# A change to a kernel

A Trainium2 kernel in raw Bass. Each change is traced through the code before it is run; then its result is given, and at the end why.

## The inputs

From the reference program:

~~~python
kernel_name = 'mk_cond_resid_d2_seqx_r4_6ac598'
_drawn_inputs = setup_inputs
def setup_inputs(seed: int=0):
    np.random.seed(seed)
    _w = jnp.asarray
    def _rec_inputs():
        import jax
        import jax.numpy as jnp
        _rk = jax.random.key(seed)
        x = 7.22e-05 + 1 * jax.random.normal(jax.random.fold_in(_rk, 1), (16, 256, 512), jnp.float32)
        _lenS = 256 - jax.random.randint(jax.random.fold_in(_rk, 7), (16,), 0, max(1, 256 // 4) + 1, jnp.int32)
        _lenS2 = 256 - jax.random.randint(jax.random.fold_in(_rk, 8), (16,), 0, max(1, 256 // 4) + 1, jnp.int32)
        cond_2048 = jax.random.bernoulli(jax.random.fold_in(_rk, 11), 0.5063, (16, 512)).astype(jnp.float32)
        return (x, cond_2048)
    x, cond_2048 = _rec_inputs()
    def _L0_cond_setup():
        import jax, jax.numpy as jnp
        import numpy as np
        NH = 8
        NEG = -1e+30
        key = jax.random.key(seed)
        k1, k2, k3, k4 = jax.random.split(key, 4)
        B, D, T = (4, 256, 512)
        x = jax.random.normal(k1, (B, D, T), dtype=jnp.float32)
        mask = jax.random.randint(k2, (B, T), 0, 2).astype(jnp.float32)
        lim = float(np.sqrt(6.0 / (D + D)))
        Wq = jax.random.uniform(k3, (D, D), dtype=jnp.float32, minval=-lim, maxval=lim)
        Wo = jax.random.uniform(k4, (D, D), dtype=jnp.float32, minval=-lim, maxval=lim)
        return {'x': x, 'mask': mask, 'Wq': Wq, 'Wo': Wo}
    _L0_cond_all = _L0_cond_setup()
    _L0_cond_in = {k: v for k, v in _L0_cond_all.items() if k in ('Wq', 'Wo')}
    del _L0_cond_all
    def _L1_cond_setup():
        import jax, jax.numpy as jnp
        import numpy as np
        B, T, D = (16, 128, 512)
        key = jax.random.key(seed)
        k0, k1, k2, k3 = jax.random.split(key, 4)
        scale = 1.0 / np.sqrt(D)
        return {'initial_state': jax.random.normal(k0, (B, D), jnp.float32), 'inputs': jax.random.normal(k1, (B, T, D), jnp.float32), 'W_ih': jax.random.normal(k2, (D, 3 * D), jnp.float32) * scale, 'W_hh': jax.random.normal(k3, (D, 3 * D), jnp.float32) * scale, 'b_ih': jnp.zeros((3 * D,), jnp.float32), 'b_hh': jnp.zeros((3 * D,), jnp.float32)}
    _L1_cond_all = _L1_cond_setup()
    _L1_cond_in = {k: v for k, v in _L1_cond_all.items() if k in ('W_ih', 'W_hh', 'b_ih', 'b_hh')}
    del _L1_cond_all
    return {'x': x, 'cond_2048': cond_2048, 'L0_cond_Wq': _L0_cond_in['Wq'], 'L0_cond_Wo': _L0_cond_in['Wo'], 'L1_cond_W_ih': _L1_cond_in['W_ih'], 'L1_cond_W_hh': _L1_cond_in['W_hh'], 'L1_cond_b_ih': _L1_cond_in['b_ih'], 'L1_cond_b_hh': _L1_cond_in['b_hh']}
def setup_inputs(seed=0):
    import zlib
    import numpy as np
    out = dict(_drawn_inputs(seed))
    spreads = {'L1_cond_b_ih': (0.0, 0.1), 'L1_cond_b_hh': (0.0, 0.1)}
    factors = {}
    for name, (base, spread) in spreads.items():
        noise = np.random.default_rng([zlib.crc32(name.encode()), seed]).standard_normal(out[name].shape)
        drawn = base * np.exp(spread * noise) if base else spread * noise
        out[name] = jnp.asarray(drawn.astype(out[name].dtype))
    for name, factor in factors.items():
        out[name] = (out[name] * factor).astype(out[name].dtype)
    return out
~~~

## The kernel

This version passes the check below. Lines that stand in the diff are not repeated here, as marked.

~~~python
from contextlib import ExitStack
import concourse.bass as bass
from concourse import mybir
F32 = mybir.dt.float32
BF16 = mybir.dt.bfloat16
ALU = mybir.AluOpType
ACT = mybir.ActivationFunctionType
AX = mybir.AxisListType
P = 128
B = 16
D = 256
T = 512
NH = 8
DK = D // NH
HG = P // DK
NG = NH // HG
GROUPS = B * NG
KT = T // P
TILES = KT * HG
# ... lines 20 to 25 stand in the diff
CHUNKS = D // CH
CB = CH * B
FILL = 7
EVAC = [3, 5, 7]
GATES = 3
STACKED = 16 * (12 + 2)
PLACED = 16 * 2
# ... lines 33 to 41 stand in the diff
        return ctx.enter_context(nc.psum_tensor(name, [P, 512], F32))
    def sem(name):
        return ctx.enter_context(nc.semaphore(name))
    wq = sb("wq", [P, NG, D])
    wo = sb("wo", [P, NG, D])
    x_proj = sb("x_proj", [P, NG, T])
    x_res = sb("x_res", [P, NG, T])
    mask_cols = sb("mask_cols", [P, T])
    mask_rows = sb("mask_rows", [B, T])
    live = sb("live", [B, T], BF16)
    dead = sb("dead", [B, T], BF16)
    q_all = sb("q_all", [P, T])
    q_live = sb("q_live", [P, T])
    q_rest = sb("q_rest", [P, T])
# ... lines 56 to 65 stand in the diff
    diag = sb("diag", [HG * KT, KT, P])
    max_rows = sb("max_rows", [HG * KT, KT, P])
    max_hi = sb("max_hi", [HG * KT, KT, P], BF16)
    max_lo = sb("max_lo", [HG * KT, KT, P], BF16)
    ones = sb("ones", [P, DK])
    sums = sb("sums", [P, T])
    raw = sb("raw", [P, T])
    inv_sum = sb("inv_sum", [P, T])
    context = [sb(f"context_{g}", [P, T]) for g in range(NG)]
    peek = [ps(f"peek_{i}") for i in range(2)]
    score = [ps(f"score_{i}") for i in range(2)]
    pv = ps("pv")
    psum_p = ps("psum_p")
    small = ps("small")
    final = ps("final")
    const_in, x_in, mask_in, xres_in = sem("const_in"), sem("x_in"), sem("mask_in"), sem("xres_in")
    mrow_in, live_made, dead_made, mrow_out = sem("mrow_in"), sem("live_made"), sem("dead_made"), sem("mrow_out")
    ones_made = sem("ones_made")
    q_done, q_copied, q_masked = sem("q_done"), sem("q_copied"), sem("q_masked")
    hi_made, rest_made, mid_made, lo_made, rest2_made = (sem("hi_made"), sem("rest_made"), sem("mid_made"),
                                                         sem("lo_made"), sem("rest2_made"))
    stacked = sem("stacked")
    v_turned, v_copied = sem("v_turned"), sem("v_copied")
    peek_done, peek_used = sem("peek_done"), sem("peek_used")
    max_turned, max_spread, maxhi_made, maxlo_made, max_in = (sem("max_turned"), sem("max_spread"),
                                                              sem("maxhi_made"), sem("maxlo_made"), sem("max_in"))
    score_done, probs_made = sem("score_done"), sem("probs_made")
    round_done, inv_made, context_made = sem("round_done"), sem("inv_made"), sem("context_made")
# ... lines 94 to 131 stand in the diff
                (q_mid, mid_made, ((keys1, 1), (qrys1, 2), (keys2, 1), (qrys2, 1))),
                (q_lo, lo_made, ((keys1, 3), (qrys2, 0))),
# ... lines 134 to 174 stand in the diff
        pool.wait_ge(live_made, 1)
# ... lines 176 to 230 stand in the diff
        dve.wait_ge(mrow_in, 16)
        dve.tensor_copy(live[:, :], mask_rows[:, :]).then_inc(live_made, 1)
# ... lines 233 to 351 stand in the diff
                    for g in range(NG):
# ... lines 353 to 390 stand in the diff
    cond = sb("cond", [P, P])
    xc = [sb(f"xc_{c}", [P, KF, CB]) for c in range(2)]
    gi = [sb(f"gi_{c}", [P, GATES, KF, CH, B]) for c in range(2)]
    sum_r, sum_n, sum_z = sb("sum_r", [P, P]), sb("sum_n", [P, P]), sb("sum_z", [P, P])
    cond_turned = sb("cond_turned", [P, P])
    r_pre, r_gate, hn, rhn, n_pre, n_gate, z_pre, z_gate, diff, zdiff = (
        sb(name, [P, KF, B]) for name in ("r_pre", "r_gate", "hn", "rhn", "n_pre", "n_gate",
                                          "z_pre", "z_gate", "diff", "zdiff"))
    y = sb("y", [P, KF, CB])
    y_rows = sb("y_rows", [P, T])
    rn = ps("rn")
# ... lines 402 to 407 stand in the diff
    xc_made, gi_summed, gi_made = sem("xc_made"), sem("gi_summed"), sem("gi_made")
    rn_done, z_done, r_turned, n_turned, z_turned = (
        sem("rn_done"), sem("z_done"), sem("r_turned"), sem("n_turned"), sem("z_turned"))
    rpre_made, hn_made, r_made, rhn_made, npre_made, n_made = (
        sem("rpre_made"), sem("hn_made"), sem("r_made"), sem("rhn_made"), sem("npre_made"), sem("n_made"))
    zpre_made, z_made, diff_made, zdiff_made = sem("zpre_made"), sem("z_made"), sem("diff_made"), sem("zdiff_made")
    y_made, y_done, y_copied, y_out = sem("y_made"), sem("y_done"), sem("y_copied"), sem("y_out")
    out_d = io["out"].rearrange("b t f -> t b f")
    block = ctx.enter_context(nc.Block())
    def chunked(eng, chunk):
        chunk(0, 0)
        chunk(1, 1)
        with eng.Fori(1, CHUNKS // 2 - 1) as pair:
            chunk(2 * pair, 0)
            chunk(2 * pair + 1, 1)
        chunk(CHUNKS - 2, 0)
        chunk(CHUNKS - 1, 1)
    def is_first(c):
        return isinstance(c, int) and c == 0
    def is_last(c):
        return isinstance(c, int) and c == CHUNKS - 1
    def batches(sums):
        return sums[:, :].rearrange("p (k b) -> p k b", k=KF)[:, :, 0:B]
    def old_state(side, s):
        if s:
            return state[side][:, :, s - 1, :]
# ... lines 434 to 439 stand in the diff
            sp.wait_ge(y_copied, c + 1)
            sp.dma_start(out_d[bass.ds(c * CH, CH), :, :], y_rows[:, :]).then_inc(y_out, 16)
        chunked(sp, chunk)
        sp.wait_ge(y_out, 16 * CHUNKS)
    @block.gpsimd
    def _(pool):
        pool.memset(cond[:, :], 0.0).then_inc(zeroed, 1)
        pool.wait_ge(zeroed, 1)
        for k in range(KF):
            pool.dma_start(cond[DK * k:DK * k + B, :],
                           io["mask"].rearrange("b (k j u) -> b k j u", k=KF, j=KF)[:, :, k, :]).then_inc(cond_in, 16)
        def fetch(c, side):
            pool.tensor_copy(xc[side][:, :, :].rearrange("p k (t b) -> p k t b", t=CH),
                             xT[:, :, bass.ds(c * CH, CH), :]).then_inc(xc_made, 1)
        fetch(0, 0)
        def chunk(c, side):
            if not is_last(c):
                wait(pool, gi_made, GATES * c)
                wait(pool, y_made, c)
                fetch(c + 1, 1 - side)
            pool.wait_ge(state_made, c * CH + CH + 1)
            pool.wait_ge(xc_made, c + 1)
            wait(pool, y_done, c)
            pool.tensor_tensor(y[:, :, :], state[side][:, :, :, :].rearrange("p k s b -> p k (s b)"),
                               xc[side][:, :, :], ALU.add).then_inc(y_made, 1)
        chunked(pool, chunk)
    @block.scalar
    def _(act):
        def copy_y(c):
            act.wait_ge(y_done, c + 1)
            wait(act, y_out, 16 * c)
            act.activation(y_rows[:, :], y_turned[:, :], ACT.Copy).then_inc(y_copied, 1)
        def chunk(c, side):
            for s in range(CH):
                t = c * CH + s
                act.wait_ge(rpre_made, t + 1)
                act.activation(r_gate[:, :, :], r_pre[:, :, :], ACT.Sigmoid).then_inc(r_made, 1)
                act.wait_ge(npre_made, t + 1)
                act.activation(n_gate[:, :, :], n_pre[:, :, :], ACT.Tanh).then_inc(n_made, 1)
                act.wait_ge(zpre_made, t + 1)
                act.activation(z_gate[:, :, :], z_pre[:, :, :], ACT.Sigmoid).then_inc(z_made, 1)
                if s == 2 and not is_first(c):
                    copy_y(c - 1)
        chunked(act, chunk)
        copy_y(CHUNKS - 1)
    @block.vector
    def _(dve):
        dve.memset(rn[:, :], 0.0).then_inc(psum_zeroed, 1)
        dve.memset(z[:, :], 0.0).then_inc(psum_zeroed, 1)
        dve.wait_ge(b_in, 32)
        dve.tensor_tensor(bias_i[:, 0:2 * KF], bias_i[:, 0:2 * KF], bias_h[:, 0:2 * KF],
                          ALU.add).then_inc(b_made, 1)
        dve.wait_ge(cond_in, 16 * KF)
        dve.transpose(cond_turned[:, :], cond[:, :]).then_inc(h0_turned, 1)
        dve.wait_ge(h0_turned, 1)
        dve.tensor_copy(state[1][:, :, CH - 1, :], batches(cond_turned)).then_inc(state_made, 1)
        dve.wait_ge(b_made, 1)
        def bias(vec, q, shape):
            return vec[:, KF * q:KF * q + KF].rearrange("p (k o) -> p k o", o=1).to_broadcast(shape)
        def gates(c, side, q):
            dve.wait_ge(gi_summed, GATES * c + q + 1)
            dve.tensor_tensor(gi[side][:, q, :, :, :].rearrange("p k s b -> p k (s b)"),
                              gi_sum[q][:, :].rearrange("p (k n) -> p k n", k=KF),
                              bias(bias_i, q, [P, KF, CB]), ALU.add).then_inc(gi_made, 1)
        for q in range(GATES):
            gates(0, 0, q)
        def chunk(c, side):
            for s in range(CH):
                t = c * CH + s
                if s == 0:
                    dve.wait_ge(gi_made, GATES * c + GATES)
                    if not isinstance(c, int) or c >= 2:
# ... lines 512 to 521 stand in the diff
                dve.wait_ge(hn_made, t + 1)
                dve.wait_ge(r_made, t + 1)
                dve.tensor_tensor(rhn[:, :, :], r_gate[:, :, :], hn[:, :, :], ALU.mult).then_inc(rhn_made, 1)
                dve.wait_ge(rhn_made, t + 1)
                dve.tensor_tensor(n_pre[:, :, :], rhn[:, :, :], gi[side][:, 2, :, s, :],
                                  ALU.add).then_inc(npre_made, 1)
                dve.wait_ge(z_done, t + 1)
                dve.transpose(sum_z[:, :], z[:, 0:P]).then_inc(z_turned, 1)
                dve.wait_ge(z_turned, t + 1)
                dve.tensor_tensor(z_pre[:, :, :], batches(sum_z), gi[side][:, 1, :, s, :],
                                  ALU.add).then_inc(zpre_made, 1)
                dve.wait_ge(n_made, t + 1)
                dve.tensor_tensor(diff[:, :, :], old_state(side, s), n_gate[:, :, :],
                                  ALU.subtract).then_inc(diff_made, 1)
                dve.wait_ge(diff_made, t + 1)
                dve.wait_ge(z_made, t + 1)
                dve.tensor_tensor(zdiff[:, :, :], z_gate[:, :, :], diff[:, :, :], ALU.mult).then_inc(zdiff_made, 1)
                dve.wait_ge(zdiff_made, t + 1)
                dve.tensor_tensor(state[side][:, :, s, :], n_gate[:, :, :], zdiff[:, :, :],
                                  ALU.add).then_inc(state_made, 1)
                if s in EVAC and not is_last(c):
                    gates(c + 1, 1 - side, EVAC.index(s))
# ... lines 544 to 550 stand in the diff
                q, m, k = f // (KF * KF), f // KF % KF, f % KF
                if f == 0:
                    pe.wait_ge(xc_made, c + 1)
                if m == 0 and k == 0:
                    wait(pe, gi_made, GATES * (c - 1) + q + 1)
                at = T * q + P * m
                mm = pe.matmul(gi_sum[q][:, P * m:P * m + P], wih[:, k, at:at + P], xc[side][:, k, :],
                               start=(k == 0), stop=(k == KF - 1))
                if m == KF - 1 and k == KF - 1:
                    mm.then_inc(gi_summed, 1)
        def turn_y(c):
            pe.wait_ge(y_made, c + 1)
            wait(pe, y_copied, c)
            for k in range(KF):
# ... lines 565 to 570 stand in the diff
                               whh[:, k, j, first:last], start=(k == 0), stop=(k == KF - 1))
            return mm
        def chunk(c, side):
            for s in range(CH):
                t = c * CH + s
                done = FILL * max(s - 1, 0)
                pe.wait_ge(state_made, t + 1)
                for k in range(KF):
                    mm = recur(rn, side, s, k, 0, 2 * P)
                mm.then_inc(rn_done, 1)
                for k in range(KF):
                    mm = recur(z, side, s, k, 2 * P, 3 * P)
                mm.then_inc(z_done, 1)
                if s == 1 and not is_first(c):
                    turn_y(c - 1)
                if s and not is_last(c):
                    gate_sums(c + 1, 1 - side, done, done + FILL)
        chunked(pe, chunk)
        turn_y(CHUNKS - 1)
def build(nc, io):
# ... lines 591 to 603 stand in the diff
    from concourse.bass_utils import run_bass_kernel_spmd
    w_hh = np.asarray(L1_cond_W_hh).reshape(T, GATES, KF, KF, DK)[:, [0, 2, 1]]
    arrays = {
        "x": x,
        "mask": cond_2048,
        "wq": np.asarray(L0_cond_Wq).T.reshape(D, NG, HG, DK).transpose(0, 1, 3, 2).reshape(D, D),
        "wo": np.asarray(L0_cond_Wo).T,
        "wih": L1_cond_W_ih,
        "whh": w_hh.transpose(0, 3, 1, 2, 4).reshape(T, GATES * T),
        "b_ih": np.asarray(L1_cond_b_ih).reshape(GATES * KF, P).T,
        "b_hh": np.asarray(L1_cond_b_hh).reshape(GATES * KF, P).T,
        "ident": np.eye(P, dtype=np.float32),
        "diag": -np.kron(np.eye(KT, dtype=np.float32), np.ones((HG, P), np.float32)),
    }
    arrays = {name: np.ascontiguousarray(a) for name, a in arrays.items()}
    nc = bacc.Bacc("TRN2", target_bir_lowering=False, num_devices=1)
    io = {name: nc.dram_tensor("in_" + name, a.shape, F32, kind="ExternalInput").ap() for name, a in arrays.items()}
    io["out"] = nc.dram_tensor("out_0", (B, D, T), F32, kind="ExternalOutput").ap()
    io["live"] = nc.dram_tensor("live_rows", (B, T), BF16, kind="Internal").ap()
    io["dead"] = nc.dram_tensor("dead_rows", (B, T), BF16, kind="Internal").ap()
    build(nc, io)
    result = run_bass_kernel_spmd(nc, [{"in_" + name: a for name, a in arrays.items()}], core_ids=[0])
    return result.results[0]["out_0"]
~~~

## The check

Each version is built for the chip and then run in the instruction-level simulator with its race detector on. The run must end, and the outputs must be finite and agree with the reference within bounds. A version can fail by a data race, a semaphore race, a deadlock, NaN or inf, wrong values, a read of memory that it has not written, or a refusal by the build. The simulator fills memory that was never written with NaN and refuses most reads of bytes that still belong to an earlier tile.

## Change 1, to the kernel above

~~~diff
--- before.py
+++ after.py
@@ -20,6 +20,8 @@
 BIG = 1e30
 SCALE = DK ** -0.5
 PASS2 = 2 * DK + 2 * KT + 1
+RING = 6
+PEEKS = [0, 5, 10, 16, 16]
 P_RING = 2
 KF = T // P
 CH = 8
@@ -33,9 +35,22 @@
 def wait(eng, sem, value):
     if not isinstance(value, int) or value > 0:
         eng.wait_ge(sem, value)
+class Group:
+    def __init__(self, turn, c):
+        self.turn, self.c = turn, c
+        self.n = c if isinstance(turn, int) else turn * RING + c
+        self.batch = c // NG if isinstance(turn, int) else turn * (RING // NG) + c // NG
+        self.half, self.third = c % NG, c % 3
+    @property
+    def exists(self):
+        return not isinstance(self.n, int) or 0 <= self.n < GROUPS
+    def shift(self, k):
+        return Group(self.turn, self.c + k)
+    def is_at(self, n):
+        return isinstance(self.n, int) and self.n == n
 def early(eng, value):
     return value if isinstance(value, int) else eng.compute_val(value)
-def attention(nc, ctx, io, xT, ident, whh, wih, w_in):
+def attention(nc, ctx, io, xT, ident, wih, w_in):
     def sb(name, shape, dt=F32):
         return ctx.enter_context(nc.sbuf_tensor(name, shape, dt))
     def ps(name):
@@ -56,10 +71,10 @@
     q_hi = sb("q_hi", [P, T], BF16)
     q_mid = sb("q_mid", [P, T], BF16)
     q_lo = sb("q_lo", [P, T], BF16)
-    keys1 = [sb(f"keys1_{p}", [P, HG, T], BF16) for p in range(2)]
-    qrys1 = [sb(f"qrys1_{p}", [P, HG, T], BF16) for p in range(2)]
-    keys2 = [sb(f"keys2_{p}", [P, HG, T], BF16) for p in range(2)]
-    qrys2 = [sb(f"qrys2_{p}", [P, HG, T], BF16) for p in range(2)]
+    keys1 = [sb(f"keys1_{p}", [P, HG, T], BF16) for p in range(3)]
+    qrys1 = [sb(f"qrys1_{p}", [P, HG, T], BF16) for p in range(3)]
+    keys2 = [sb(f"keys2_{p}", [P, HG, T], BF16) for p in range(3)]
+    qrys2 = [sb(f"qrys2_{p}", [P, HG, T], BF16) for p in range(3)]
     vals = [sb(f"vals_{p}", [P, KT, P]) for p in range(2)]
     probs = sb("probs", [P, P_RING, HG, T])
     row_max = sb("row_max", [P, HG * KT])
@@ -94,38 +109,28 @@
     sums_copied = sem("sums_copied")
     final_done, final_used = sem("final_done"), sem("final_used")
     x_d = io["x"].rearrange("b (g p) t -> b p g t", p=P)
-    def next_group(b, g, n=1):
-        return (b, g + n) if g + n < NG else (b + (g + n) // NG, (g + n) % NG)
-    def exists(b):
-        return not isinstance(b, int) or 0 <= b < B
-    def number(b, g):
-        return b * NG + g
     block = ctx.enter_context(nc.Block())
     def staged(eng, stage):
-        stage(-1, 0)
-        stage(-1, 1)
-        stage(0, 0)
-        stage(0, 1)
-        with eng.Fori(1, B - 1) as b:
-            for g in range(NG):
-                stage(b, g)
-        stage(B - 1, 0)
-        stage(B - 1, 1)
-        stage(B, 0)
+        for c in range(-2, RING):
+            stage(Group(0, c))
+        with eng.Fori(1, GROUPS // RING) as turn:
+            for c in range(RING):
+                stage(Group(turn, c))
+        for c in range(GROUPS // RING * RING, GROUPS + 2):
+            stage(Group(0, c))
+    def finished(G):
+        return G.shift(-NG) if G.half == NG - 1 else None
     @block.sync
     def _(sp):
         sp.dma_start(wq[:, :, :], io["wq"].rearrange("(g p) n -> p g n", p=P)).then_inc(const_in, 16)
-        sp.dma_start(wo[:, :, :], io["wo"].rearrange("(g p) n -> p g n", p=P)).then_inc(const_in, 16)
-        sp.dma_start(ident[:, :], io["ident"]).then_inc(const_in, 16)
-        sp.dma_start(diag[:, :, :], io["diag"].rearrange("r (a c) -> r a c", a=KT)).then_inc(const_in, 16)
-        def load_x(b):
-            wait(sp, q_done, number(b, 0))
-            sp.dma_start(x_proj[:, :, :], x_d[b]).then_inc(x_in, 16)
-            wait(sp, q_masked, number(b, 0))
-            sp.dma_start(mask_cols[:, :], io["mask"][bass.ds(b, 1), :].partition_broadcast(P)).then_inc(mask_in, 16)
-        def stack(b, g):
-            n = number(b, g)
-            made_at, read_at = early(sp, n + 1), early(sp, TILES * (n - 1))
+        def load_x(G):
+            wait(sp, q_done, G.n)
+            sp.dma_start(x_proj[:, :, :], x_d[G.batch]).then_inc(x_in, 16)
+            wait(sp, q_masked, G.n)
+            sp.dma_start(mask_cols[:, :],
+                         io["mask"][bass.ds(G.batch, 1), :].partition_broadcast(P)).then_inc(mask_in, 16)
+        def stack(G):
+            made_at, read_at = early(sp, G.n + 1), early(sp, TILES * (G.n - 2))
             wait(sp, score_done, read_at)
             for part, made, places in (
                 (q_hi, hi_made, ((keys1, 0), (qrys1, 0), (qrys1, 1), (keys1, 2), (qrys1, 3), (keys2, 0))),
@@ -134,41 +139,42 @@
             ):
                 sp.wait_ge(made, made_at)
                 for buffers, quarter in places:
-                    sp.dma_start(buffers[g][DK * quarter:DK * quarter + DK, :, :],
+                    sp.dma_start(buffers[G.third][DK * quarter:DK * quarter + DK, :, :],
                                  part[:, :]).then_inc(stacked, 16)
             at = 2 * DK + 2 * KT
             for buffers, row in ((keys2, "dead"), (qrys2, "live")):
-                sp.dma_start(buffers[g][at:at + 1, :, :],
-                             io[row][bass.ds(b, 1), :].rearrange("o (h t) -> o h t", h=1)
+                sp.dma_start(buffers[G.third][at:at + 1, :, :],
+                             io[row][bass.ds(G.batch, 1), :].rearrange("o (h t) -> o h t", h=1)
                              .to_broadcast([1, HG, T])).then_inc(stacked, 16)
-        def place_max(b, g):
-            n = number(b, g)
+        def place_max(G):
             for part, made, at in ((max_hi, maxhi_made, 2 * DK), (max_lo, maxlo_made, 2 * DK + KT)):
-                sp.wait_ge(made, n + 1)
-                sp.dma_start(qrys2[g][at:at + KT, :, :], part[:, :, :]).then_inc(max_in, 16)
-        def stage(b, g):
-            b1, g1 = next_group(b, g)
-            b2, g2 = next_group(b, g, 2)
-            if isinstance(b, int) and (b, g) == (0, 1):
+                sp.wait_ge(made, G.n + 1)
+                sp.dma_start(qrys2[G.third][at:at + KT, :, :], part[:, :, :]).then_inc(max_in, 16)
+        def stage(G):
+            after, projected = G.shift(1), G.shift(2)
+            if projected.exists and projected.half == 0:
+                load_x(projected)
+            if G.is_at(-2):
+                sp.dma_start(ident[:, :], io["ident"]).then_inc(const_in, 16)
+                sp.dma_start(diag[:, :, :], io["diag"].rearrange("r (a c) -> r a c", a=KT)).then_inc(const_in, 16)
+                sp.dma_start(wo[:, :, :], io["wo"].rearrange("(g p) n -> p g n", p=P)).then_inc(const_in, 16)
+                sp.wait_ge(mrow_out, 32)
+                sp.wait_ge(ones_made, 1 + len(keys2) + len(qrys2))
+            if G.is_at(2):
                 sp.dma_start(wih[:, :, :], io["wih"].rearrange("(k p) n -> p k n", p=P)).then_inc(w_in, 16)
-                sp.dma_start(whh[:, :, :, :],
-                             io["whh"].rearrange("(k p) (j n) -> p k j n", p=P, j=KF)).then_inc(w_in, 16)
-            if exists(b1):
-                stack(b1, g1)
-            if g2 == 0 and exists(b2):
-                load_x(b2)
-            if g == NG - 1 and exists(b):
-                wait(sp, final_done, 2 * b)
-                sp.dma_start(x_res[:, :, :], x_d[b]).then_inc(xres_in, 16)
-            if exists(b1):
-                place_max(b1, g1)
-        sp.wait_ge(mrow_out, 32)
-        sp.wait_ge(ones_made, 5)
+            if projected.exists:
+                stack(projected)
+            done = finished(G.shift(1))
+            if done and done.exists:
+                wait(sp, final_done, 2 * done.batch)
+                sp.dma_start(x_res[:, :, :], x_d[done.batch]).then_inc(xres_in, 16)
+            if after.exists:
+                place_max(after)
         staged(sp, stage)
     @block.gpsimd
     def _(pool):
         for buf in (*keys2, *qrys2):
-            pool.memset(buf[2 * DK:PASS2 + 23, :, :], 1.0).then_inc(ones_made, 1)
+            pool.memset(buf[2 * DK:3 * DK, :, :], 1.0).then_inc(ones_made, 1)
         pool.wait_ge(ones_made, len(keys2) + len(qrys2))
         pool.memset(ones[:, :], 1.0).then_inc(ones_made, 1)
         pool.dma_start(mask_rows[:, :], io["mask"]).then_inc(mrow_in, 16)
@@ -176,55 +182,50 @@
         pool.dma_start(io["live"], live[:, :]).then_inc(mrow_out, 16)
         pool.wait_ge(dead_made, 2)
         pool.dma_start(io["dead"], dead[:, :]).then_inc(mrow_out, 16)
-        def stage(b, g):
-            b2, g2 = next_group(b, g, 2)
-            if not exists(b2):
-                return
-            n = number(b2, g2)
-            pool.wait_ge(mid_made, n + 1)
-            wait(pool, stacked, STACKED * n)
-            pool.tensor_tensor(q_lo[:, :], q_rest[:, :], q_mid[:, :], ALU.subtract).then_inc(lo_made, 1)
+        def stage(G):
+            projected = G.shift(2)
+            if projected.exists:
+                pool.wait_ge(mid_made, projected.n + 1)
+                wait(pool, stacked, STACKED * projected.n)
+                pool.tensor_tensor(q_lo[:, :], q_rest[:, :], q_mid[:, :], ALU.subtract).then_inc(lo_made, 1)
         staged(pool, stage)
     @block.scalar
     def _(act):
-        def project(b, g):
-            n = number(b, g)
-            act.wait_ge(q_masked, n + 1)
-            wait(act, v_turned, n)
+        def project(G):
+            act.wait_ge(q_masked, G.n + 1)
+            wait(act, v_turned, G.n)
             act.activation(q_all[:, :], small[:, :], ACT.Copy).then_inc(q_copied, 1)
-            wait(act, stacked, STACKED * n)
-            act.activation(q_hi[:, :], q_live[:, :], ACT.Copy).then_inc(hi_made, 1)
-            act.wait_ge(rest_made, n + 1)
-            act.activation(q_mid[:, :], q_rest[:, :], ACT.Copy).then_inc(mid_made, 1)
-        def values(b, g):
-            n = number(b, g)
-            act.wait_ge(v_turned, n + 1)
-            wait(act, round_done, KT * (n - 1))
-            act.activation(vals[g][:, :, :].rearrange("p a c -> p (a c)"), small[:, :],
+        def values(G):
+            act.wait_ge(v_turned, G.n + 1)
+            wait(act, round_done, KT * (G.n - 1))
+            act.activation(vals[G.half][:, :, :].rearrange("p a c -> p (a c)"), small[:, :],
                            ACT.Copy).then_inc(v_copied, 1)
-        def finish(b):
+        def finish(batch):
             for half in range(2):
-                act.wait_ge(final_done, 2 * b + half + 1)
-                act.activation(xT[:, 2 * half:2 * half + 2, :, bass.ds(b, 1)].rearrange("p k t o -> p k (t o)"),
+                act.wait_ge(final_done, 2 * batch + half + 1)
+                act.activation(xT[:, 2 * half:2 * half + 2, :, bass.ds(batch, 1)].rearrange("p k t o -> p k (t o)"),
                                final[:, :].rearrange("p (k t) -> p k t", k=2), ACT.Copy).then_inc(final_used, 1)
-        def stage(b, g):
-            b1, g1 = next_group(b, g)
-            b2, g2 = next_group(b, g, 2)
-            n = number(b, g)
+        def stage(G):
+            after, projected, done = G.shift(1), G.shift(2), finished(G)
             for i in range(KT):
-                if exists(b):
+                if G.exists:
                     for h in range(HG):
-                        act.wait_ge(score_done, TILES * n + HG * i + h + 1)
-                        if h == 0 and (not isinstance(b, int) or KT * n + i >= P_RING):
-                            act.wait_ge(round_done, KT * n + i - P_RING + 1)
+                        act.wait_ge(score_done, TILES * G.n + HG * i + h + 1)
+                        if h == 0:
+                            wait(act, round_done, KT * G.n + i - P_RING + 1)
                         act.activation(probs[:, i % P_RING, h, :], score[h % 2][:, :], ACT.Exp,
                                        scale=SCALE).then_inc(probs_made, 1)
-                if i == 1 and exists(b1):
-                    values(b1, g1)
-                if i == 2 and g == 0 and exists(b - 1):
-                    finish(b - 1)
-            if exists(b2):
-                project(b2, g2)
+                        if i == 1 and h == 0 and after.exists:
+                            values(after)
+                        if i == 2 and h == 0 and projected.exists:
+                            project(projected)
+                else:
+                    if i == 1 and after.exists:
+                        values(after)
+                    if i == 2 and projected.exists:
+                        project(projected)
+            if done and done.exists:
+                finish(done.batch)
         staged(act, stage)
     @block.vector
     def _(dve):
@@ -233,119 +234,117 @@
         dve.tensor_scalar(mask_rows[:, :], mask_rows[:, :], -1.0, None, ALU.add).then_inc(dead_made, 1)
         dve.wait_ge(dead_made, 1)
         dve.tensor_scalar(dead[:, :], mask_rows[:, :], BIG, None, ALU.mult).then_inc(dead_made, 1)
-        def project(b, g):
-            n = number(b, g)
+        def project(G):
+            n = G.n
+            dve.wait_ge(mask_in, 16 * (G.batch + 1))
             dve.wait_ge(q_done, n + 1)
-            dve.wait_ge(mask_in, 16 * (b + 1))
-            wait(dve, hi_made, n)
             dve.tensor_tensor(q_live[:, :], small[:, :], mask_cols[:, :], ALU.mult).then_inc(q_masked, 1)
+            wait(dve, stacked, STACKED * n)
+            dve.wait_ge(q_masked, n + 1)
+            dve.tensor_copy(q_hi[:, :], q_live[:, :]).then_inc(hi_made, 1)
+            wait(dve, lo_made, n)
             dve.wait_ge(hi_made, n + 1)
-            dve.wait_ge(q_masked, n + 1)
-            wait(dve, lo_made, n)
             dve.tensor_tensor(q_rest[:, :], q_live[:, :], q_hi[:, :], ALU.subtract).then_inc(rest_made, 1)
-        def maxima(b, g):
-            n = number(b, g)
-            wait(dve, max_turned, n)
-            for i in range(KT):
-                for h in range(HG):
-                    dve.wait_ge(peek_done, TILES * n + HG * i + h + 1)
-                    dve.tensor_reduce(row_max[:, HG * i + h:HG * i + h + 1], peek[h % 2][:, :], AX.X,
-                                      ALU.max).then_inc(peek_used, 1)
-        def spread(b, g):
-            n = number(b, g)
+            dve.wait_ge(rest_made, n + 1)
+            dve.tensor_copy(q_mid[:, :], q_rest[:, :]).then_inc(mid_made, 1)
+        def maxima(G, first, last):
+            if first == 0:
+                wait(dve, max_turned, G.n)
+            for s in range(first, last):
+                dve.wait_ge(peek_done, TILES * G.n + s + 1)
+                dve.tensor_reduce(row_max[:, s:s + 1], peek[s % 2][:, :], AX.X, ALU.max).then_inc(peek_used, 1)
+        def spread(G):
+            n = G.n
             dve.wait_ge(max_turned, n + 1)
             turned = small[0:HG * KT, 0:P].rearrange("r (o c) -> r o c", o=1).to_broadcast([HG * KT, KT, P])
             dve.tensor_tensor(max_rows[:, :, :], turned, diag[:, :, :], ALU.mult).then_inc(max_spread, 1)
+            wait(dve, max_in, PLACED * n)
             dve.wait_ge(max_spread, n + 1)
-            wait(dve, max_in, PLACED * n)
             dve.tensor_copy(max_hi[:, :, :], max_rows[:, :, :]).then_inc(maxhi_made, 1)
             dve.wait_ge(maxhi_made, n + 1)
             dve.tensor_tensor(max_lo[:, :, :], max_rows[:, :, :], max_hi[:, :, :],
                               ALU.subtract).then_inc(maxlo_made, 1)
-        def normalise(b, g):
-            n = number(b, g)
-            dve.wait_ge(round_done, KT * (n + 1))
+        def take_sums(G):
+            wait(dve, context_made, G.n)
+            dve.wait_ge(round_done, KT * (G.n + 1))
             dve.tensor_copy(sums[:, :], psum_p[:, :]).then_inc(sums_copied, 1)
-            wait(dve, context_made, n)
             dve.tensor_copy(raw[:, :], pv[:, :]).then_inc(sums_copied, 1)
-            dve.wait_ge(sums_copied, 2 * n + 2)
+        def normalise(G):
+            dve.wait_ge(sums_copied, 2 * G.n + 2)
             dve.reciprocal(inv_sum[:, :], sums[:, :]).then_inc(inv_made, 1)
-            dve.wait_ge(inv_made, n + 1)
-            if not isinstance(b, int) or b >= 1:
-                dve.wait_ge(final_done, 2 * b)
-            dve.tensor_tensor(context[g][:, :], raw[:, :], inv_sum[:, :], ALU.mult).then_inc(context_made, 1)
-        def stage(b, g):
-            b0, g0 = (b, g - 1) if g else (b - 1, NG - 1)
-            b1, g1 = next_group(b, g)
-            b2, g2 = next_group(b, g, 2)
-            if exists(b0):
-                normalise(b0, g0)
-            if exists(b1):
-                maxima(b1, g1)
-                spread(b1, g1)
-            if exists(b2):
-                project(b2, g2)
+            wait(dve, final_done, 2 * (G.batch - 1))
+            dve.wait_ge(inv_made, G.n + 1)
+            dve.tensor_tensor(context[G.half][:, :], raw[:, :], inv_sum[:, :], ALU.mult).then_inc(context_made, 1)
+        def stage(G):
+            before, after, projected = G.shift(-1), G.shift(1), G.shift(2)
+            for i in range(KT):
+                if after.exists:
+                    maxima(after, PEEKS[i], PEEKS[i + 1])
+                if i == 0 and before.exists:
+                    take_sums(before)
+                if i == 1 and projected.exists:
+                    project(projected)
+            if after.exists:
+                spread(after)
+            if before.exists:
+                normalise(before)
         dve.wait_ge(const_in, 64)
         staged(dve, stage)
     @block.tensor
     def _(pe):
         pe.wait_ge(const_in, 64)
-        pe.wait_ge(ones_made, 5)
-        def project(b, g):
-            n = number(b, g)
-            pe.wait_ge(x_in, 16 * (b + 1))
-            wait(pe, max_spread, n)
+        pe.wait_ge(ones_made, 1 + len(keys2) + len(qrys2))
+        def project(G):
+            pe.wait_ge(x_in, 16 * (G.batch + 1))
+            wait(pe, v_copied, G.n)
             for k in range(NG):
-                mm = pe.matmul(small[:, :], wq[:, k, P * g:P * g + P], x_proj[:, k, :],
+                mm = pe.matmul(small[:, :], wq[:, k, P * G.half:P * G.half + P], x_proj[:, k, :],
                                start=(k == 0), stop=(k == NG - 1))
             mm.then_inc(q_done, 1)
-        def peeks(b, g, i):
-            n = number(b, g)
-            if i == 0:
-                pe.wait_ge(stacked, STACKED * (n + 1))
-            for h in range(HG):
-                wait(pe, peek_used, TILES * n + HG * i + h - 1)
-                pe.matmul(peek[h % 2][:, :], keys1[g][:, h, P * i:P * i + P], qrys1[g][:, h, :],
+        def peeks(G, first, last):
+            if first == 0:
+                pe.wait_ge(stacked, STACKED * (G.n + 1))
+            for s in range(first, last):
+                i, h = s // HG, s % HG
+                wait(pe, peek_used, TILES * G.n + s - 1)
+                pe.matmul(peek[s % 2][:, :], keys1[G.third][:, h, P * i:P * i + P], qrys1[G.third][:, h, :],
                           start=True, stop=True).then_inc(peek_done, 1)
-        def turn_max(b, g):
-            n = number(b, g)
-            pe.wait_ge(peek_used, TILES * (n + 1))
-            pe.wait_ge(v_copied, n + 1)
+        def turn_max(G):
+            pe.wait_ge(peek_used, TILES * (G.n + 1))
+            n2 = min(G.n + 2, GROUPS) if isinstance(G.n, int) else G.n + 2
+            pe.wait_ge(q_copied, n2)
             pe.transpose(small[0:HG * KT, 0:P], row_max[:, :], ident[:, :]).then_inc(max_turned, 1)
-        def turn_values(b, g):
-            n = number(b, g)
-            pe.wait_ge(q_copied, n + 1)
+        def turn_values(G):
+            pe.wait_ge(q_copied, G.n + 1)
+            wait(pe, max_spread, G.n)
             for a in range(KT):
                 mm = pe.transpose(small[:, P * a:P * a + P], q_all[:, P * a:P * a + P], ident[:, :])
             mm.then_inc(v_turned, 1)
-        def scores(b, g, i):
-            n = number(b, g)
+        def score_tile(G, i, h):
+            wait(pe, probs_made, TILES * G.n + HG * i + h - 1)
+            pe.matmul(score[h % 2][:, :], keys1[G.third][:, h, P * i:P * i + P], qrys1[G.third][:, h, :],
+                      start=True, stop=False)
+            if i == 0 and h == 0:
+                pe.wait_ge(max_in, PLACED * (G.n + 1))
+            pe.matmul(score[h % 2][:, :], keys2[G.third][0:PASS2, h, P * i:P * i + P],
+                      qrys2[G.third][0:PASS2, h, :], start=False, stop=True).then_inc(score_done, 1)
+        def weigh(G, i):
+            if i == 0:
+                wait(pe, sums_copied, 2 * G.n)
+                pe.wait_ge(v_copied, G.n + 1)
+            pe.wait_ge(probs_made, TILES * G.n + HG * (i + 1))
             for h in range(HG):
-                wait(pe, probs_made, TILES * n + HG * i + h - 1)
-                pe.matmul(score[h % 2][:, :], keys1[g][:, h, P * i:P * i + P], qrys1[g][:, h, :],
-                          start=True, stop=False)
-                if i == 0 and h == 0:
-                    pe.wait_ge(max_in, PLACED * (n + 1))
-                pe.matmul(score[h % 2][:, :], keys2[g][0:PASS2, h, P * i:P * i + P], qrys2[g][0:PASS2, h, :],
-                          start=False, stop=True).then_inc(score_done, 1)
-        def weigh(b, g, i):
-            n = number(b, g)
-            if i == 0:
-                wait(pe, sums_copied, 2 * n)
-                pe.wait_ge(v_copied, n + 1)
-            pe.wait_ge(probs_made, TILES * n + HG * (i + 1))
-            for h in range(HG):
-                pe.matmul(pv[DK * h:DK * h + DK, :], vals[g][:, i, h:P:HG], probs[:, i % P_RING, h, :],
+                pe.matmul(pv[DK * h:DK * h + DK, :], vals[G.half][:, i, h:P:HG], probs[:, i % P_RING, h, :],
                           start=(i == 0), stop=(i == KT - 1))
             for h in range(HG):
                 mm = pe.matmul(psum_p[DK * h:DK * h + DK, :], ones[:, :], probs[:, i % P_RING, h, :],
                                start=(i == 0), stop=(i == KT - 1))
             mm.then_inc(round_done, 1)
-        def finish(b):
-            pe.wait_ge(context_made, NG * (b + 1))
-            pe.wait_ge(xres_in, 16 * (b + 1))
+        def finish(G):
+            pe.wait_ge(context_made, G.n + 1)
+            pe.wait_ge(xres_in, 16 * (G.batch + 1))
             for half in range(2):
-                wait(pe, final_used, 2 * b + half)
+                wait(pe, final_used, 2 * G.batch + half)
                 for kk in range(2):
                     k = 2 * half + kk
                     at = D * kk
@@ -353,38 +352,42 @@
                         pe.matmul(final[:, at + P * g:at + P * g + P], x_res[:, g, P * k:P * k + P], ident[:, :],
                                   start=(kk == 0 and g == 0), stop=False, is_transpose=True, skip_group_check=True)
                     for g in range(NG):
-                        mm = pe.matmul(final[:, at:at + D], context[g][:, P * k:P * k + P], wo[:, g, :],
-                                       start=False, stop=(g == NG - 1), skip_group_check=True)
+                        mm = pe.matmul(final[:, at:at + D], context[g][:, P * k:P * k + P],
+                                       wo[:, g, :], start=False, stop=(g == NG - 1), skip_group_check=True)
                 mm.then_inc(final_done, 1)
-        def stage(b, g):
-            b0, g0 = (b, g - 1) if g else (b - 1, NG - 1)
-            b1, g1 = next_group(b, g)
-            b2, g2 = next_group(b, g, 2)
+        def stage(G):
+            before, after, projected, done = G.shift(-1), G.shift(1), G.shift(2), finished(G)
             for i in range(KT):
-                if exists(b):
-                    scores(b, g, i)
-                if i == 0 and exists(b0):
-                    weigh(b0, g0, KT - 1)
-                if i >= 1 and exists(b):
-                    weigh(b, g, i - 1)
-                if exists(b1):
-                    peeks(b1, g1, i)
-                if i == 0 and exists(b1):
-                    turn_values(b1, g1)
-                if i == 2 and g == 0 and exists(b0):
-                    finish(b0)
-            if exists(b1):
-                turn_max(b1, g1)
-            if exists(b2):
-                project(b2, g2)
+                at = PEEKS[i]
+                for h in range(HG):
+                    if G.exists:
+                        score_tile(G, i, h)
+                    more = PEEKS[i] + (PEEKS[i + 1] - PEEKS[i]) * (h + 1) // HG
+                    if after.exists:
+                        peeks(after, at, more)
+                    at = more
+                if i == 0 and after.exists:
+                    turn_values(after)
+                if i == 0 and before.exists:
+                    weigh(before, KT - 1)
+                if i == 1 and projected.exists:
+                    project(projected)
+                if i >= 1 and G.exists:
+                    weigh(G, i - 1)
+                if i == 2:
+                    if after.exists:
+                        turn_max(after)
+            if done and done.exists:
+                finish(done)
         staged(pe, stage)
-def gru(nc, ctx, io, xT, ident, whh, wih, w_in):
+def gru(nc, ctx, io, xT, ident, wih, w_in):
     def sb(name, shape, dt=F32):
         return ctx.enter_context(nc.sbuf_tensor(name, shape, dt))
     def ps(name):
         return ctx.enter_context(nc.psum_tensor(name, [P, 512], F32))
     def sem(name):
         return ctx.enter_context(nc.semaphore(name))
+    whh = sb("whh", [P, KF, KF, GATES * P])
     bias_i = sb("bias_i", [P, GATES * KF])
     bias_h = sb("bias_h", [P, GATES * KF])
     state = [sb(f"state_{c}", [P, KF, CH, B]) for c in range(2)]
@@ -402,6 +405,7 @@
     z = ps("z")
     gi_sum = [ps(f"gi_sum_{q}") for q in range(GATES)]
     y_turned = ps("y_turned")
+    whh_in = sem("whh_in")
     b_in, cond_in, b_made, zeroed, psum_zeroed = (sem("b_in"), sem("cond_in"), sem("b_made"), sem("zeroed"),
                                                   sem("psum_zeroed"))
     h0_turned, state_made = sem("h0_turned"), sem("state_made")
@@ -434,6 +438,8 @@
         return state[1 - side][:, :, CH - 1, :]
     @block.sync
     def _(sp):
+        sp.dma_start(whh[:, :, :, :],
+                     io["whh"].rearrange("(k p) (j n) -> p k j n", p=P, j=KF)).then_inc(whh_in, 16)
         sp.dma_start(bias_i[:, :], io["b_ih"]).then_inc(b_in, 16)
         sp.dma_start(bias_h[:, :], io["b_hh"]).then_inc(b_in, 16)
         def chunk(c, side):
@@ -512,10 +518,10 @@
                         dve.wait_ge(y_made, c - 1)
                 dve.wait_ge(rn_done, t + 1)
                 dve.transpose(sum_r[:, :], rn[:, 0:P]).then_inc(r_turned, 1)
+                dve.transpose(sum_n[:, :], rn[:, P:2 * P]).then_inc(n_turned, 1)
                 dve.wait_ge(r_turned, t + 1)
                 dve.tensor_tensor(r_pre[:, :, :], batches(sum_r), gi[side][:, 0, :, s, :],
                                   ALU.add).then_inc(rpre_made, 1)
-                dve.transpose(sum_n[:, :], rn[:, P:2 * P]).then_inc(n_turned, 1)
                 dve.wait_ge(n_turned, t + 1)
                 dve.tensor_tensor(hn[:, :, :], batches(sum_n), bias(bias_h, 2, [P, KF, B]),
                                   ALU.add).then_inc(hn_made, 1)
@@ -544,7 +550,7 @@
         chunked(dve, chunk)
     @block.tensor
     def _(pe):
-        pe.wait_ge(w_in, 32)
+        pe.wait_ge(w_in, 16)
         pe.wait_ge(psum_zeroed, 2)
         def gate_sums(c, side, first, last):
             for f in range(first, min(last, GATES * KF * KF)):
@@ -565,6 +571,7 @@
                 mm = pe.transpose(y_turned[:, P * k:P * k + P], y[:, k, :], ident[:, :])
             mm.then_inc(y_done, 1)
         gate_sums(0, 0, 0, GATES * KF * KF)
+        pe.wait_ge(whh_in, 16)
         def recur(sums, side, s, k, first, last):
             for j in range(KF):
                 mm = pe.matmul(sums[DK * j:DK * j + B, 0:last - first], old_state(side, s)[:, k, :],
@@ -591,13 +598,12 @@
     with ExitStack() as ctx:
         xT = ctx.enter_context(nc.sbuf_tensor("xT", [P, KF, D, B], F32))
         ident = ctx.enter_context(nc.sbuf_tensor("ident", [P, P], F32))
-        whh = ctx.enter_context(nc.sbuf_tensor("whh", [P, KF, KF, GATES * P], F32))
         wih = ctx.enter_context(nc.sbuf_tensor("wih", [P, KF, GATES * T], F32))
         w_in = ctx.enter_context(nc.semaphore("w_in"))
         with ExitStack() as inner:
-            attention(nc, inner, io, xT, ident, whh, wih, w_in)
+            attention(nc, inner, io, xT, ident, wih, w_in)
         with ExitStack() as inner:
-            gru(nc, inner, io, xT, ident, whh, wih, w_in)
+            gru(nc, inner, io, xT, ident, wih, w_in)
 def kernel(x, cond_2048, L0_cond_Wq, L0_cond_Wo, L1_cond_W_ih, L1_cond_W_hh, L1_cond_b_ih, L1_cond_b_hh):
     import numpy as np
     import concourse.bacc as bacc
~~~

### Trace

1. Hunks in diff order.
- Constants `RING = 6`, `PEEKS`; class `Group` (n, batch, half = c % 2, third = c % 3); `attention` loses `whh`.
- keys1, qrys1, keys2, qrys2 go from 2 to 3 copies, indexed by `third`.
- `staged` unrolls -2..5, runs turns 1..4 of six, then 30..33; `finished(G)` is G-2 on odd halves.
- sync: DMA order, `stack` moved to `projected`, x_res load, `ones_made` 7.
- gpsimd: memset rows 64 to 96, `q_lo`.
- scalar: q_hi and q_mid leave; `values`, `project` and `finish` move within the stage.
- vector: `project` now makes q_hi and q_mid; `maxima` is split; `take_sums` and `normalise` are split, and the `final_done` wait changes.
- tensor: `small` is reused in a new order (turn_values, project, turn_max); `finish` goes to the end of the stage.
- gru: `whh` becomes local with `whh_in`; `w_in` becomes 16; sum_n transpose moves up.

2. Do the indices cover the groups? GROUPS = 16 * 2 = 32 and 32 // 6 = 5, so turns 1 to 4 give n = 6..29, after -2..5 and before 30..33. With turn = 4, c = 5, `projected` is n = 31 and its batch is 12 + 7 // 2 = 15. 6 is divisible by 2 and by 3, so half and third agree across turns; c = -1 gives half 1 and third 2, as it should. The coverage is complete.

3. Can `stack` overwrite keys still being read? Group N uses third N % 3, last used by N-3. `read_at` = TILES * (N - 2) is the completion of all 16 score tiles of N-3, and the peeks of N-3 precede those on the PE queue. `place_max(after)` comes one SP stage after that group's `stack`, so it inherits the wait. The first uses wait for `ones_made` 7: six memsets plus `ones`. The `score_done` wait closes this.

4. Is PSUM `small` safe in its new order? With after = N, `turn_values(N)` waits `q_copied` N+1, and ACT waited `q_masked` N+1 before that copy, so both readers of the projection are finished; it also waits `max_spread` N, so the earlier maxima are consumed. `project(N+1)` waits `v_copied` N+1. `turn_max(N)` waits `q_copied` N+2, capped at 32 at the end; its `peek_used` wait covers row_max. Every overwrite has a reader's wait before it.

5. Does the interleaving deadlock? In PE stage G, `project(projected)` at i = 1 needs `values(after)`. ACT runs that after the exponential of tile (1, 0), which needs score tile (1, 0), already issued, and `round_done` KT * n, from `weigh(before, 3)` at i = 0. ACT `project` at i = 2, h = 0 needs `q_masked`, which DVE makes at its i = 1 after `take_sums(before)`, itself needing only `weigh(before, 3)`. `turn_max` needs peeks 0..15, all issued by the end of i = 2. SP's `xres` wait is `final_done` 2 * done.batch, met by the previous batch's finish. No cycle appears.

6. Do q_hi, q_mid and q_lo keep their readers' waits? DVE waits `stacked` 224 * n before q_hi, which covers the DMA readers of all three parts. `lo_made` n precedes q_rest. Pool repeats the stacked wait. Ordered.

7. Does `context` keep its reader's wait? The list remains two buffers: `context = [sb(f"context_{g}", [P, T]) for g in range(NG)]`, indexed by `G.half`. PE `finish` reads both in `pe.matmul(final[:, at:at + D], context[g][:, P * k:P * k + P], ...)`. Formerly DVE waited `final_done` 2 * b before writing for batch b, meaning that batches 0..b-1 had finished. Now the line is `wait(dve, final_done, 2 * (G.batch - 1))`, one batch less.

8. Does the new schedule excuse that? `finish(done)` of batch b-1 has done.n = 2b-1, hence runs at the end of PE stage 2b+1. DVE stage 2b+1 has `before` = 2b, half 0, batch b, and ends with `normalise(before)`, which writes context[0]. Take b = 1, stage 3. DVE writes context[0] for group 2 with value 2 * 0 = 0, so `wait` emits nothing. PE at the end of stage 3 runs `finish` for group 1, waiting `context_made` 2 and `xres_in` 16; it reads context[0] as group 0 left it.

9. Could some other wait order the read before the write? Before the write DVE passes `sums_copied`, `inv_made`, and in `spread(after)` `max_turned` 5 and `max_in` 128. `max_turned` comes from `turn_max` at i = 2 of PE stage 3; the finish matmuls follow it, past the scores and `weigh(G, 2)` of i = 3. `take_sums(before)` waits `round_done` 12, from i = 0 of stage 3. `max_in` 128 belongs to groups up to 3. None is incremented at or after the finish. In the other direction, `context_made` 2 is met by groups 0 and 1, so PE does not wait for DVE's third write either. The two accesses are unordered. The Trainium skill's overview page says that engines are independent and that unsynchronised concurrent access to the same memory is a hazard.

10. Middle and last trips: turn 2, c = 3 is G = 15, b = 7; DVE waits `final_done` 12 while finish of batch 6 would raise it from 12 to 14, so the gap repeats. At b = 15, stage 31, it waits 28 where batch 14 raises to 30. When the overwrite wins, batch b's half 0 would be used in batch b-1, giving wrong values also.

11. Remaining places. x_proj reload waits `q_done` n; x_res reload waits the earlier batch's `final_done`. vals[half] waits `round_done` KT * (N - 1), covering N-2. Weights: `wih` gives 16 on `w_in`, and `whh` has its own `whh_in` 16 before `recur`. SBUF: whh (24576 bytes per partition) leaves attention, the extra copies add 4 * 4096 = 16384, so attention shrinks. The sum_n transpose still follows `rn_done`, and hn still waits `n_turned`.

12. Weighing: indexing, `small`, key ring and semaphore cycle hold. The lowered `final_done` count leaves DVE's write of context[0] unordered with PE's finish of the previous batch, from stage 3 on and on every schedule. The race should be met before the stale products reach any output, so a data race is forecast, with wrong values only behind it.

Verdict before the run: it fails with a data race (chance of passing: 4 in 100).

### Result

The version failed with a data race.

~~~text
RaceCondition: Single-core race (core 0)
WRITE(context_0) without proper synchronization with prior op READ(context_0) which is PE instruction #368, but this WRITE is only synchronized with PE instructions through #349.
Prior Instruction I-3261 :  PE Matmult out=[dt.float32@final_set:[[512, 128], [1, 256]]] in=[dt.float32@wo_set:[[512, 128], [1, 256]], dt.float32@context_0_set:[[512, 128], [1, 128]]] start_tensor_calc=False stop_tensor_calc=False tile_size=(128, 128) tile_position=(0, 0) 
Current Instruction I-1821 : DVE TensorTensor wait:S[inv_made]>=3 out=[dt.float32@context_0_set:[[512, 128], [1, 512]]] in=[dt.float32@raw_set:[[512, 128], [1, 512]], dt.float32@inv_sum_set:[[512, 128], [1, 512]]] op=AluOpType.mult  update:S[context_made]++1
~~~

## Trying a fix

Steps 7 to 9 found this fault: DVE's write of `context_0` at `inv_made` 3 is group 2, ordered with PE only through #349, while finish's read is #368. The lowered `final_done` count must be `2 * G.batch` again, keeping the new schedule.

~~~diff
--- before.py
+++ after.py
@@ -273,5 +273,5 @@
             dve.wait_ge(sums_copied, 2 * G.n + 2)
             dve.reciprocal(inv_sum[:, :], sums[:, :]).then_inc(inv_made, 1)
-            wait(dve, final_done, 2 * (G.batch - 1))
+            wait(dve, final_done, 2 * G.batch)
             dve.wait_ge(inv_made, G.n + 1)
             dve.tensor_tensor(context[G.half][:, :], raw[:, :], inv_sum[:, :], ALU.mult).then_inc(context_made, 1)
~~~

Each context write for batch b now follows both halves of the finish of batch b-1. The new risk is a cycle: in stage 2b+1 DVE waits for PE's last step. That finish needs only context from stage 2b, x_res from SP stage 2b and ACT's copy, while `turn_max` is fed by maxima that precede `normalise`. No cycle is found, and the uncapped last waits reach 30. A hidden second fault in the rearranged queues remains possible. Chance of passing: 88 in 100.

The patched version passed the check.

The pass confirms that the restored count orders DVE's write after PE's `finish` of the previous batch; a chip run was not made. It cures the fault with no more order than the buffer needs. It gives up the overlap of that write with the previous batch's `finish`, and one line of the change. The half 1 writes were already ordered by the `round_done` wait in `take_sums`, whose last increment comes from the PE stage after that `finish`, so no other place needs mending.

## Why change 1 failed

The deciding rule comes from the code: before DVE overwrites `context[0]` for batch b, PE's `finish` of batch b-1 must have read it, which means `final_done` at 2b.

In the first kernel, `dve.wait_ge(final_done, 2 * b)` protected the buffer.

A chip would be exposed too: the Trainium skill's overview says that engines run independently and that unsynchronised access to the same memory is a real hazard.

The trace in hindsight. The verdict before the run was right. Steps 7 to 9 decided it: the count lowered by one batch, the value 0 (so no wait) at stage 3, and the last PE increments that DVE sees.

Step 5 has one slip. `take_sums` "itself needing only" `weigh(before, 3)` is false: it also has `wait(dve, context_made, G.n)`, met by DVE's own earlier `normalise`. It makes no cycle, and the patched version ran to its end.

The result settles the doubt of step 8, whether the schedule excuses the lower count. It does not test the wrong values of step 10.

To carry over. When a rescheduling changes the count a writer waits for before reusing a buffer, put the first reuse's number into the wait and find the increment that follows the previous reader. If the buffer count is unchanged and the old count was the smallest that covered that reader, a wait lowered by one generation needs another wait ordering it.
